# A change to a kernel

A Trainium2 kernel in raw Bass. Each change is traced through the code before it is run; then its result is given, and at the end why.

## The inputs

From the reference program:

~~~python
kernel_name = 'mk_metaformer_d1_conv_nhwc128_2e5e94'
_drawn_inputs = setup_inputs
def setup_inputs(seed: int = 0):
    np.random.seed(seed)
    _w = jnp.asarray
    def _rec_inputs():
        import jax
        import jax.numpy as jnp
        _gk = jax.random.key(seed)
        x = -0.000125 + 0.9999 * jax.random.normal(jax.random.fold_in(_gk, 1), (16, 128, 128, 128), jnp.float32)
        return x
    x = _rec_inputs()
    def _L0_conv_setup():
        import jax, jax.numpy as jnp
        import numpy as np
        DIM = 128
        WS = 4
        NUM_HEADS = 4
        key = jax.random.key(seed)
        k1, k2, k3, k4 = jax.random.split(key, 4)
        x = jax.random.normal(k1, (16, 128, 128, DIM), dtype=jnp.float32)
        w_qkv = jax.random.normal(k2, (DIM, 3 * DIM), dtype=jnp.float32) * (1.0 / np.sqrt(DIM))
        w_proj = jax.random.normal(k3, (DIM, DIM), dtype=jnp.float32) * (1.0 / np.sqrt(DIM))
        b_proj = jax.random.normal(k4, (DIM,), dtype=jnp.float32) * 0.01
        return {'x': x, 'w_qkv': w_qkv, 'w_proj': w_proj, 'b_proj': b_proj}
    _L0_conv_all = _L0_conv_setup()
    _L0_conv_in = {k: v for k, v in _L0_conv_all.items() if k in ('w_qkv', 'w_proj', 'b_proj', )}
    del _L0_conv_all
    def _L0_ffn_setup():
        import jax, jax.numpy as jnp
        import numpy as np
        B, S, D, E, H, O, K = (512, 2048, 128, 64, 512, 128, 8)
        key = jax.random.key(seed)
        k0, k1, k2, k3 = jax.random.split(key, 4)
        x = jax.random.normal(k0, (B, S, D), dtype=jnp.float32)
        gate_w = jax.random.normal(k1, (E, D), dtype=jnp.float32) * (1.0 / np.sqrt(D))
        gate_b = jnp.zeros((E,), dtype=jnp.float32)
        weight1 = jax.random.uniform(k2, (E, D + 1, H), dtype=jnp.float32, minval=-1.0, maxval=1.0) * (1.0 / np.sqrt(D + 1))
        weight2 = jax.random.uniform(k3, (E, H + 1, O), dtype=jnp.float32, minval=-1.0, maxval=1.0) * (1.0 / np.sqrt(H + 1))
        return {'x': x, 'gate_w': gate_w, 'gate_b': gate_b, 'weight1': weight1, 'weight2': weight2}
    _L0_ffn_all = _L0_ffn_setup()
    _L0_ffn_in = {k: v for k, v in _L0_ffn_all.items() if k in ('gate_w', 'gate_b', 'weight1', 'weight2', )}
    del _L0_ffn_all
    return {
        "x": x,
        "L0_conv_w_qkv": _L0_conv_in["w_qkv"],
        "L0_conv_w_proj": _L0_conv_in["w_proj"],
        "L0_conv_b_proj": _L0_conv_in["b_proj"],
        "L0_ffn_gate_w": _L0_ffn_in["gate_w"],
        "L0_ffn_gate_b": _L0_ffn_in["gate_b"],
        "L0_ffn_weight1": _L0_ffn_in["weight1"],
        "L0_ffn_weight2": _L0_ffn_in["weight2"],
    }
def setup_inputs(seed=0):
    import zlib
    import numpy as np
    out = dict(_drawn_inputs(seed))
    spreads = {'L0_ffn_gate_b': (0.0, 0.1)}
    factors = {'L0_conv_b_proj': 5.889,
     'L0_ffn_gate_w': 8.0,
     'L0_ffn_weight1': 8.0,
     'L0_ffn_weight2': 8.0}
    for name, (base, spread) in spreads.items():
        noise = np.random.default_rng([zlib.crc32(name.encode()), seed]).standard_normal(out[name].shape)
        drawn = base * np.exp(spread * noise) if base else spread * noise
        out[name] = jnp.asarray(drawn.astype(out[name].dtype))
    for name, factor in factors.items():
        out[name] = (out[name] * factor).astype(out[name].dtype)
    return out
~~~

## The kernel

This version passes the check below. Parts that the changes do not touch are left out, as marked.

~~~python
from contextlib import ExitStack
import concourse.bass as bass
from concourse import mybir
F32 = mybir.dt.float32
BF16 = mybir.dt.bfloat16
U32 = mybir.dt.uint32
ALU = mybir.AluOpType
ACT = mybir.ActivationFunctionType
# ... lines 9 to 15 stand in the diff
    HEADS = 4
    HD = C // HEADS
    J = 4
    BT = P * J
    S = HH * WW
    NBLK = B * S // BT
    CH = 8
    NCH = NBLK // CH
    QCH = NCH // B
    G = BT // 32
    K8 = 8
# ... lines 27 to 30 left out
    assert C == P and E == 64 and HID == 4 * P and BT == 4 * WW and NBLK == CH * NCH
    x_blk = x.rearrange("b h w c -> (b h w) c").rearrange("(n p j) c -> n p (j c)", p=P, j=J)
    out_rows = out.rearrange("b h w c -> (b h w) c")
    out_blk = out_rows.rearrange("(n p j) c -> n p (j c)", p=P, j=J)
    expert_dram = nc.dram_tensor("expert_rows", (B, E, C), F32, kind="Internal").ap()
    ctx = ExitStack()
    with ctx:
        def sb(name, shape, dt=F32):
            return ctx.enter_context(nc.sbuf_tensor(name, shape, dt))
        def sem(name):
            return ctx.enter_context(nc.semaphore(name))
        arena_a = sb("arena_a", [P, 8192])
        arena_b = sb("arena_b", [P, 8192])
        arena_c = sb("arena_c", [P, 4096])
        arena_d = sb("arena_d", [P, 2048])
        xin = [arena_d[:, 512 * i:512 * i + 512] for i in range(4)]
        xt = [arena_a[:, 512 * i:512 * i + 512] for i in range(8)]
        kbd = [arena_a[:, 4096 + 2048 * i:6144 + 2048 * i] for i in range(2)]
        pbd = [arena_b[:, 2048 * i:2048 * i + 2048] for i in range(2)]
        xn = [arena_b[:, 4096 + 512 * i:4608 + 512 * i] for i in range(2)]
        xnT = [arena_b[:, 5120 + 512 * i:5632 + 512 * i] for i in range(2)]
        qT = [arena_b[:, 6144 + 512 * i:6656 + 512 * i] for i in range(2)]
        kT = [arena_b[:, 7168 + 512 * i:7680 + 512 * i] for i in range(2)]
        v = [arena_c[:, 512 * i:512 * i + 512] for i in range(4)]
        pr = [arena_c[:, 2048 + 512 * i:2560 + 512 * i] for i in range(2)]
        pT = [arena_c[:, 3072 + 512 * i:3584 + 512 * i] for i in range(2)]
        gathered = arena_a[:, :].rearrange("p (n c) -> p n c", c=C)
        wsel = arena_b[:, :].rearrange("p (b n) -> p b n", b=PAIRS)
        onehot = arena_c[:, :].rearrange("p (n m) -> p n m", m=64)
        oT = [sb(f"oT{i}", [P, 512]) for i in range(2)]
# ... lines 61 to 67 stand in the diff
        gw_in = sb("gw_in", [E, C])
        gwT = sb("gwT", [P, E])
        gb2 = sb("gb2", [P, 1])
        ident = sb("ident", [P, P])
        mask_q = sb("mask_q", [P, P], BF16)
        mask_k = sb("mask_k", [P, 512], BF16)
# ... lines 74 to 85 left out
        mx = [sb(f"mx{i}", [P, G]) for i in range(2)]
        sm = [sb(f"sm{i}", [P, G]) for i in range(2)]
        rc = [sb(f"rc{i}", [P, G]) for i in range(2)]
        v8 = sb("v8", [P, 8])
        i8 = sb("i8", [P, 8], U32)
        negm = sb("negm", [P, 1])
        vals = sb("vals", [P, NCH * 8])
        toks = sb("toks", [P, NCH * 8])
        sums = sb("sums", [P, NCH])
        b1_in = sb("b1_in", [E, HID])
        b1T = sb("b1T", [P, J, E])
        b2_sb = sb("b2_sb", [P, C])
        w1r = sb("w1r", [P, RING, HID])
        w2r = sb("w2r", [P, RING, HID])
        bank = [ctx.enter_context(nc.psum_tensor(f"bank{i}", [P, 512], F32)) for i in range(8)]
        ps_x, ps_q, ps_k, ps_v, ps_s, ps_o, ps_y, ps_t = bank
        x_loaded = [sem(f"x_loaded{i}") for i in range(4)]
        stored = [sem(f"stored{i}") for i in range(8)]
        kbd_moved = [sem(f"kbd_moved{i}") for i in range(2)]
        pbd_moved = [sem(f"pbd_moved{i}") for i in range(2)]
# ... lines 106 to 110 left out
        exp_primed = sem("exp_primed")
# ... lines 112 to 122 left out
        xn_ready = sem("xn_ready")
        xb_ready = sem("xb_ready")
        x_turned = sem("x_turned")
        xnT_ready = sem("xnT_ready")
        k_done = sem("k_done")
        q_done = sem("q_done")
        v_done = sem("v_done")
        kT_ready = sem("kT_ready")
        qT_ready = sem("qT_ready")
        v_ready = sem("v_ready")
        scored = sem("scored")
        mx_ready = sem("mx_ready")
        shifted = sem("shifted")
        exp_done = sem("exp_done")
        sm_ready = sem("sm_ready")
        rc_ready = sem("rc_ready")
        p_normed = sem("p_normed")
        pT_ready = sem("pT_ready")
        pv_done = sem("pv_done")
        oT_ready = sem("oT_ready")
        y_done = sem("y_done")
        t_ready = sem("t_ready")
        tn_ready = sem("tn_ready")
        t_turned = sem("t_turned")
        tnT_ready = sem("tnT_ready")
        gate_done = sem("gate_done")
        l_ready = sem("l_ready")
# ... lines 150 to 155 stand in the diff
        w2_loaded = [sem(f"w2_loaded{i}") for i in range(RING)]
        biases_loaded = sem("biases_loaded")
        def slots(eng, step):
            for n in range(2 * CH):
# ... lines 160 to 168 stand in the diff
                if b // ring + 1 + more > 0:
                    eng.wait_ge(s[b % ring], per * (b // ring + 1 + more))
            else:
                off = 2 * CH + u - k
                c8 = n - (2 * CH + u)
                eng.wait_ge(s[off % ring], c8 * (per // ring) + per * (off // ring + 1 + more))
        def after(eng, s, value):
            if not isinstance(value, int) or value > 0:
                eng.wait_ge(s, value)
        def grouped(ap):
            return ap.rearrange("p (a g w) -> p a g w", a=16, w=2)
        def windows(ap):
            return ap.rearrange("p (g a w) -> p a g w", a=16, w=2)
        main = nc.Block()
        with main as block:
            @block.sync
            def _(sp):
                sp.dma_start(w_sb[:, :], w_qkv).then_inc(consts_loaded, 16)
                sp.dma_start(wp_sb[:, :], w_proj).then_inc(consts_loaded, 16)
                sp.dma_start(bp_sb[:, :], b_proj.rearrange("(a c) -> a c", a=1).to_broadcast([P, C]))\
                  .then_inc(consts_loaded, 16)
                sp.dma_start(gw_in[:, :], gate_w).then_inc(consts_loaded, 16)
                for h in range(2):
                    sp.dma_start(gb2[64 * h:64 * h + 64, :], gate_b.rearrange("(e a) -> e a", a=1))\
                      .then_inc(consts_loaded, 16)
                for b in range(2):
                    sp.dma_start(xin[b], x_blk[b]).then_inc(x_loaded[b], 16)
                sp.dma_start(b1_in[:, :], weight1[:, C, :]).then_inc(biases_loaded, 16)
                for h in range(2):
# ... lines 198 to 220 stand in the diff
                            sp.wait_ge(scored, n - QKV - 2 + 1)
                        after(sp, kT_ready, n - QKV + 1)
# ... lines 223 to 228 stand in the diff
                    for u in range(CH):
                        step(CH * c + (2 * CH + u), u, lambda k: True, None)
                for n in range(NBLK - CH, NBLK + CH):
                    step(n, n % CH, lambda k, n=n: 0 <= n - k < NBLK, None)
                    e = n - (NBLK - CH)
                    sp.dma_start(w1r[:, e, :], weight1[e, 0:C, :]).then_inc(w1_loaded[e], 16)
                    sp.dma_start(w2r[:, e, :], weight2[e, 0:HID, :].rearrange("(p a) o -> p (a o)", a=J))\
                      .then_inc(w2_loaded[e], 16)
                for i in range(8):
                    sp.wait_ge(stored[i], 16 * (NBLK // 8))
            @block.gpsimd
            def _(pool):
                pool.memset(ident[:, :], 0.0).then_inc(ident_zero, 1)
                pool.memset(arena_a[:, 4096:8192], 0.0).then_inc(zeroed, 1)
                pool.memset(arena_b[:, 0:4096], 0.0).then_inc(zeroed, 1)
# ... lines 244 to 246 left out
                pool.wait_ge(ident_zero, 1)
                pool.affine_select(out=ident[:, :], in_=ident[:, :], compare_op=ALU.not_equal, fill=1.0,
                                   base=0, pattern=[[-1, P]], channel_multiplier=1).then_inc(consts_set, 1)
                pool.wait_ge(consts_set, 4)
                pool.wait_ge(consts_loaded, 96)
                def step(n, u, has, chunk):
# ... lines 253 to 258 stand in the diff
                            pool.wait_ge(xn_ready, n - 2 + 1)
                        if has(LN2 + 2):
# ... lines 261 to 273 stand in the diff
                        if ln2:
                            pool.wait_ge(nmr_ready, n + 1)
                            if has(LN2 + 2):
                                pool.wait_ge(t_turned, n - LN2 - 2 + 1)
                        pool.wait_ge(rc_ready, n - SM + 1)
                        pool.tensor_tensor(b, b, rc[k][:, :].unsqueeze(2).to_broadcast([P, G, 32]), ALU.mult)\
                            .then_inc(p_normed, 1)
                    if ln2:
                        t = xt[(u - LN2) % 8]
                        k = (u - LN2) % 2
                        if not has(SM):
                            pool.wait_ge(nmr_ready, n + 1)
                            pool.wait_ge(t_turned, n - LN2 - 2 + 1)
                        for j in range(J):
                            ins = pool.tensor_scalar(tn[k][:, C * j:C * j + C], t[:, C * j:C * j + C],
                                                     rstd[i][:, 4 + j:5 + j], nmr[i][:, 4 + j:5 + j],
                                                     ALU.mult, ALU.add)
                        ins.then_inc(tn_ready, 1)
                slots(pool, step)
            @block.tensor
            def _(pe):
                pe.wait_ge(consts_set, 4)
                pe.wait_ge(consts_loaded, 96)
                pe.transpose(ps_t[:, 0:E], gw_in[:, :], ident[0:E, 0:E]).then_inc(gw_turned, 1)
                pe.wait_ge(gwT_ready, 1)
                pe.wait_ge(biases_loaded, 48)
                for a in range(J):
                    ins = pe.transpose(ps_x[:, E * a:E * a + E], b1_in[:, a::J], ident[0:E, 0:E])
                ins.then_inc(gw_turned, 1)
# ... lines 303 to 308 stand in the diff
                        for j in range(J):
# ... lines 310 to 321 stand in the diff
                        after(pe, oT_ready, n - PV)
                        pb = pbd[i].rearrange("p (g m) -> p g m", g=4)
                        vv = v[(u - PV) % 4]
                        for t in range(J):
                            for h in range(HEADS):
                                m = P * t + HD * h
# ... lines 328 to 345 stand in the diff
                                            w_sb[:, 2 * C:3 * C], start=True, stop=True)
                        ins.then_inc(v_done, 1)
                    if has(SC):
                        i = (u - SC) % 2
                        wait_uses(pe, kbd_moved, n, u, SC, 2, 64)
                        pe.wait_ge(qT_ready, n - SC + 1)
                        after(pe, shifted, n - SC)
                        pe.matmul(ps_s[:, :], mask_q[:, :], mask_k[:, :], start=True, stop=False,
                                  skip_group_check=True)
                        kk = kbd[i].rearrange("p (h m) -> p h m", h=HEADS)
                        for t in range(J):
                            for g in range(4):
                                m = 32 * (4 * t + g)
                                ins = pe.matmul(ps_s[32 * g:32 * g + 32, P * t:P * t + P], qT[i][:, m:m + 32],
                                                kk[:, :, m:m + 32], start=False, stop=(t == 3),
                                                skip_group_check=True)
                        ins.then_inc(scored, 1)
                    if has(PV):
                        pe.wait_ge(oT_ready, n - PV + 1)
                        after(pe, t_ready, n - PV)
                        for j in range(J):
                            ins = pe.matmul(ps_y[:, P * j:P * j + P], oT[(u - PV) % 2][:, P * j:P * j + P],
                                            wp_sb[:, :], start=True, stop=True)
                        ins.then_inc(y_done, 1)
                    if has(GATE):
                        pe.wait_ge(tnT_ready, n - GATE + 1)
                        for hf in range(2):
                            ins = pe.matmul(ps_t[64 * hf:64 * hf + 64, 0:256], gwT[:, :],
                                            tnT[(u - GATE) % 2][:, 256 * hf:256 * hf + 256], start=True, stop=True)
                        ins.then_inc(gate_done, 1)
                slots(pe, step)
# ... lines 377 to 383 stand in the diff
                nc.scalar.activation(gwT[:, :], ps_t[:, 0:E], ACT.Copy).then_inc(gwT_ready, 1)
                act.wait_ge(gw_turned, 2)
                nc.scalar.activation(b1T[:, :, :], ps_x[:, 0:J * E].rearrange("p (a e) -> p a e", a=J), ACT.Copy)\
# ... lines 387 to 418 stand in the diff
                        nc.scalar.activation(b, b, ACT.Exp, scale=SCALE).then_inc(exp_done, 1)
                    if has(GATE):
                        act.wait_ge(t_turned, n - GATE + 1)
                        if has(GATE + 2):
                            act.wait_ge(gate_done, n - GATE - 2 + 1)
                        nc.scalar.activation(
                            tnT[(u - GATE) % 2][:, :].rearrange("c (f p a) -> c a f p", f=2, a=2),
                            ps_t[:, :].rearrange("c (a f p) -> c a f p", a=2, f=2), ACT.Copy).then_inc(tnT_ready, 1)
                    if has(QKV):
                        i = (u - QKV) % 2
                        act.wait_ge(q_done, n - QKV + 1)
# ... lines 430 to 435 stand in the diff
                        nc.scalar.activation(v[(u - QKV) % 4], ps_v[:, :], ACT.Copy).then_inc(v_ready, 1)
                    if has(0):
                        i = u % 2
                        act.wait_ge(nmr_ready, n + 1)
                        if has(2):
                            act.wait_ge(x_turned, n - 2 + 1)
                        for j in range(J):
                            ins = nc.scalar.activation(xn[i][:, C * j:C * j + C], xin[u % 4][:, C * j:C * j + C],
# ... lines 444 to 453 stand in the diff
            def _(dve):
                dve.memset(mask_q[:, :].bitcast(U32), 0).then_inc(mask_zero, 1)
                dve.memset(mask_k[:, :].bitcast(U32), 0).then_inc(mask_zero, 1)
                dve.wait_ge(mask_zero, 2)
                for row in range(2):
# ... lines 459 to 462 left out
                dve.memset(half[64:128, :], 1.0).then_inc(half_set, 1)
                dve.wait_ge(half_set, 1)
                dve.sem_inc(chunk_kept, 1)
                dve.wait_ge(consts_set, 4)
                def step(n, u, has, chunk):
# ... lines 468 to 473 stand in the diff
                            dve.wait_ge(t_ready, n - LN2 + 1)
                            for j in range(J):
                                ins = dve.bn_stats(raw[i][:, 4 + j, :], xt[(u - LN2) % 8][:, C * j:C * j + C])
                        if ln1:
                            wait_uses(dve, x_loaded, n, u, 0, 4, 16)
                            for j in range(J):
                                ins = dve.bn_stats(raw[i][:, j, :], xin[u % 4][:, C * j:C * j + C])
# ... lines 481 to 483 left out
                        after(dve, nmr_ready, n - 1)
                        dve.tensor_tensor(mean2[i][:, lo:hi], r[:, lo:hi, 1], r[:, lo:hi, 4], ALU.add)
                        dve.tensor_tensor(mdiff[:, lo:hi], r[:, lo:hi, 1], r[:, lo:hi, 4], ALU.subtract)\
                           .then_inc(mdiff_ready, 1)
                        dve.tensor_tensor(csum[:, lo:hi], r[:, lo:hi, 2], r[:, lo:hi, 5], ALU.add)\
                           .then_inc(csum_ready, 1)
                        dve.wait_ge(mdiff_ready, n + 1)
                        dve.scalar_tensor_tensor(out=mdiff2[:, lo:hi], in0=mdiff[:, lo:hi], scalar=C / 4.0,
# ... lines 492 to 494 left out
                        dve.wait_ge(mdiff2_ready, n + 1)
                        dve.tensor_tensor(cvar[:, lo:hi], mdiff2[:, lo:hi], csum[:, lo:hi], ALU.add)\
                           .then_inc(cvar_ready, 1)
                        dve.wait_ge(cvar_ready, n + 1)
                        after(dve, rstd_ready, n - 1)
# ... lines 500 to 522 stand in the diff
                            dve.wait_ge(xn_ready, n - 2 + 1)
                        if has(LN2 + 2):
                            dve.wait_ge(tn_ready, n - LN2 - 2 + 1)
# ... lines 526 to 553 stand in the diff
                        dve.max_index(i8[:, :], v8[:, :], logits[:, :]).then_inc(i8_ready, 1)
                        dve.tensor_copy(vals[:, bass.ds(8 * chunk, 8)], v8[:, :])
                        dve.wait_ge(i8_ready, chunk + 1)
                        dve.tensor_scalar(toks[:, bass.ds(8 * chunk, 8)], i8[:, :], 2.0, half[:, 0:1],
                                          ALU.mult, ALU.add).then_inc(chunk_kept, 1)
                slots(dve, step)
# ... lines 560 to 566 stand in the diff
        rel_m = sb("rel_m", [P, PAIRS, 8])
        den = sb("den", [P, PAIRS])
        rden = sb("rden", [P, PAIRS])
        top_v = sb("top_v", [P, PAIRS, K8])
        top_i = sb("top_i", [P, PAIRS, K8], U32)
        top_f = sb("top_f", [P, 64])
# ... lines 573 to 585 left out
        pooled = tn[0], tn[1]
        pooledT = arena_c[:, 1024:2048].rearrange("p (b r e) -> p b r e", r=2, e=E)
        hid = oT
        rows_out = tnT
        tok_rows = logits[:, 0:1024]
        hits = logits[:, 1024:2048]
        outs = [arena_c[:, 2048 + 512 * i:2560 + 512 * i].rearrange("p (a o) -> p a o", a=J) for i in range(2)]
        expert_out = arena_c[:, 0:1024].rearrange("p (b c) -> p b c", c=C)
# ... lines 594 to 629 left out
        cm8 = cand_v[:, :, :, :].rearrange("p b f (q k) -> p b (f q) k", k=K8)[:, :, :, 0]
        with nc.Block() as block:
            @block.sync
            def _(sp):
                sp.wait_ge(based, 1)
                for par in range(2):
                    for hf in range(2):
                        d, s = slice(64 * par, 64 * par + 64), slice(64 * hf, 64 * hf + 64)
                        sp.dma_start(cand_v[d, :, hf, :],
                                     vals[s, :].rearrange("p (b r m) -> p b r m", r=2, m=4 * K8)[:, :, par, :])\
                          .then_inc(cands_moved, 16)
                        sp.dma_start(cand_t[d, :, hf, :],
                                     toks[s, :].rearrange("p (b r m) -> p b r m", r=2, m=4 * K8)[:, :, par, :])\
                          .then_inc(cands_moved, 16)
                        sp.dma_start(cand_s[d, :, hf, :],
                                     sums[s, :].rearrange("p (b r m) -> p b r m", r=2, m=4)[:, :, par, :])\
                          .then_inc(cands_moved, 16)
                for e in range(RING, E):
                    sp.wait_ge(o_done, (e - RING) // 8 + 1)
                    sp.dma_start(w1r[:, e % RING, :], weight1[e, 0:C, :]).then_inc(w1_loaded[e % RING], 16)
                    sp.dma_start(w2r[:, e % RING, :], weight2[e, 0:HID, :].rearrange("(p a) o -> p (a o)", a=J))\
                      .then_inc(w2_loaded[e % RING], 16)
                for i in range(2):
                    sp.wait_ge(o_stored[i], 128)
                for par in range(2):
                    sp.dma_start(expert_out[64 * par:64 * par + 64, :, :],
# ... lines 656 to 658 left out
            def _(pool):
                pool.iota(chunk_base[:, :, :], pattern=[[2 * 256 * CH, NCH], [0, K8]], base=0, channel_multiplier=0,
# ... lines 661 to 665 left out
                last = earlier[:, (K8 - 1) * P:]
# ... lines 667 to 669 left out
                for n in range(64):
                    pool.indirect_dma_start(gathered[:, n, :], None, out_rows,
                                            bass.IndirectOffsetOnAxis(ap=toku[:, n:n + 1], axis=0))\
# ... lines 673 to 675 left out
                for b in range(PAIRS):
                    for q in range(2):
# ... lines 678 to 680 left out
                        for k in range(4):
                            n = K8 * b + 4 * q + k
                            pool.indirect_dma_start(out_rows, bass.IndirectOffsetOnAxis(ap=put_u[:, n:n + 1], axis=0),
# ... lines 684 to 687 left out
            def _(dve):
# ... lines 689 to 695 left out
                t3 = toks[:, :].rearrange("p (c k) -> p c k", k=K8)
                dve.tensor_tensor(t3, t3, chunk_base[:, :, :], ALU.add).then_inc(based, 1)
                dve.wait_ge(cands_moved, 12 * 16)
                keep(dve.tensor_reduce(top_m[:, :], cv64, X, ALU.max))
                kept()
                dve.tensor_tensor(rel_m[:, :, :], cm8, top_m[:, :].unsqueeze(2).to_broadcast([P, PAIRS, 8]),
                                  ALU.subtract).then_inc(m_shift, 1)
# ... lines 703 to 712 left out
                keep(dve.tensor_tensor(onehot, iota64[:, :].unsqueeze(1).to_broadcast([P, 64, 64]),
                                       top_f[:, :].unsqueeze(2).to_broadcast([P, 64, 64]), ALU.is_equal))
                kept()
                for b in range(PAIRS):
                    o = onehot[:, K8 * b:K8 * b + K8, :]
                    ins = dve.tensor_tensor(o, o, ct64[:, b, :].unsqueeze(1).to_broadcast([P, K8, 64]), ALU.mult)
                keep(ins)
                kept()
                keep(dve.tensor_reduce(tokf[:, :], onehot, X, ALU.add))
# ... lines 722 to 724 left out
                dve.tensor_tensor(top_p[:, :].rearrange("p (b k) -> p b k", k=K8), tv,
                                  top_m[:, :].unsqueeze(2).to_broadcast([P, PAIRS, K8]), ALU.subtract)\
# ... lines 727 to 730 left out
                keep(dve.tensor_reduce(den[:, :], rel_m[:, :, :], X, ALU.add))
                kept()
                keep(dve.reciprocal(rden[:, :], den[:, :]))
                kept()
                dve.wait_ge(v_exp, 1)
                tp = top_p[:, :].rearrange("p (b k) -> p b k", k=K8)
                keep(dve.tensor_tensor(tp, tp, rden[:, :].unsqueeze(2).to_broadcast([P, PAIRS, K8]), ALU.mult))
# ... lines 738 to 747 left out
                dve.tensor_scalar(g_var[:, :], g_mv[:, :, 1], 1e-5, None, ALU.add).then_inc(g_var_ready, 1)
# ... lines 749 to 754 left out
                keep(dve.tensor_reduce(g_off[:, :], g_mean[:, :].rearrange("p (b k) -> p b k", k=K8), X, ALU.add))
                kept()
                for k in range(K8):
                    for b in range(PAIRS):
                        n = K8 * b + k
                        dst = pooled[b // 4][:, C * (b % 4):C * (b % 4) + C]
                        if k == 0:
                            ins = dve.tensor_scalar(dst, gathered[:, n, :], g_coef[:, n:n + 1], g_off[:, b:b + 1],
                                                    ALU.mult, ALU.add)
                        else:
                            ins = dve.scalar_tensor_tensor(out=dst, in0=gathered[:, n, :], scalar=g_coef[:, n:n + 1],
                                                           in1=dst, op0=ALU.mult, op1=ALU.add)
                    if k < K8 - 1:
# ... lines 768 to 770 left out
                def bias_hidden(g):
# ... lines 772 to 774 left out
                    dve.tensor_tensor(
                        hid[g % 2][:, :].rearrange("p (e a b) -> p e a b", e=8, a=J),
                        ps_h[g % 2][:, :].rearrange("p (e a b) -> p e a b", e=8, a=J),
                        b1T[:, :, 8 * g:8 * g + 8].rearrange("p a e -> p e a").unsqueeze(3)
                        .to_broadcast([P, 8, J, B]), ALU.add).then_inc(h_biased, 1)
                def select(b):
                    dve.wait_ge(tokr_copied, b + 1)
                    for k in range(K8):
# ... lines 783 to 810 left out
                for b in range(PAIRS):
                    for q in range(2):
# ... lines 813 to 815 left out
                        dve.tensor_tensor(rows, ps_r[q][:, :], rows, ALU.add).then_inc(rows_added, 1)
            @block.scalar
            def _(act):
                act.wait_ge(m_shift, 1)
                nc.scalar.activation(rel_m[:, :, :], rel_m[:, :, :], ACT.Exp).then_inc(m_exp, 1)
                act.wait_ge(v_shift, 1)
                nc.scalar.activation(top_p[:, :], top_p[:, :], ACT.Exp).then_inc(v_exp, 1)
                for q in range(2):
                    act.wait_ge(pooled_turned, q + 1)
                    nc.scalar.activation(pooledT[:, 4 * q:4 * q + 4, :, :].rearrange("p b r e -> p (b r e)"),
                                         ps_e[q][:, :], ACT.Copy).then_inc(pooledT_ready, 1)
# ... lines 827 to 833 left out
                for g in range(NE):
# ... lines 835 to 837 left out
                    if g % 2:
# ... lines 839 to 842 left out
                        for q in range(4):
                            nc.scalar.activation(outs[big % 2][32 * q:32 * q + B, :, :].rearrange("p a o -> p (a o)"),
                                                 ps_e[big % 2][32 * q:32 * q + B, :], ACT.Copy).then_inc(o_copied, 1)
# ... lines 846 to 926 left out
~~~

## The check

Each version is built for the chip and then run in the instruction-level simulator with its race detector on. The run must end, and the outputs must be finite and agree with the reference within bounds. A version can fail by a data race, a semaphore race, a deadlock, NaN or inf, wrong values, a read of memory that it has not written, or a refusal by the build. The simulator fills memory that was never written with NaN and refuses most reads of bytes that still belong to an earlier tile.

## Change 1, to the kernel above

~~~diff
--- before.py
+++ after.py
@@ -9,7 +9,7 @@
 X = mybir.AxisListType.X
 P = 128
 MASKED = -1e30
-XT, QKV, SC, SM, PT, PV, LN2, GATE = 1, 2, 3, 4, 5, 6, 7, 8
+XT, QKV, SC, SM, PT, PV, ADD, LN2, GATE = 1, 2, 3, 4, 5, 6, 7, 8, 9
 def metaformer_layer(nc, x, w_qkv, w_proj, b_proj, gate_w, gate_b, weight1, weight2, out):
     B, HH, WW, C = x.shape
     E, _, HID = weight1.shape
@@ -61,7 +61,7 @@
         tn = [sb(f"tn{i}", [P, 512]) for i in range(2)]
         tnT = [sb(f"tnT{i}", [P, 512]) for i in range(2)]
         logits = sb("logits", [P, CH * 256])
-        junk = sb("junk", [P, CH * 256], BF16)
+        early = sb("early", [P, 512])
         w_sb = sb("w_sb", [P, 3 * C])
         wp_sb = sb("wp_sb", [P, C])
         bp_sb = sb("bp_sb", [P, C])
@@ -150,6 +150,7 @@
         v8_ready = sem("v8_ready")
         i8_ready = sem("i8_ready")
         negm_ready = sem("negm_ready")
+        early_copied = sem("early_copied")
         chunk_kept = sem("chunk_kept")
         chunk_summed = sem("chunk_summed")
         w1_loaded = [sem(f"w1_loaded{i}") for i in range(RING)]
@@ -160,9 +161,9 @@
                 step(n, n % CH, lambda k, n=n: 0 <= n - k < NBLK, None)
             with eng.Fori(0, NCH - 2) as c:
                 for u in range(CH):
-                    step(CH * c + (2 * CH + u), u, lambda k: True, c if u < 2 else None)
-            for n in range(NBLK, NBLK + CH + 1):
-                step(n, n % CH, lambda k, n=n: 0 <= n - k < NBLK, n // CH - 2 if n % CH < 2 else None)
+                    step(CH * c + (2 * CH + u), u, lambda k: True, c)
+            for n in range(NBLK, NBLK + CH + 4):
+                step(n, n % CH, lambda k, n=n: 0 <= n - k < NBLK, n // CH - 2)
         def wait_uses(eng, s, n, u, k, ring, per, more=0):
             b = n - k
             if isinstance(b, int):
@@ -198,23 +199,15 @@
                     sp.dma_start(b2_sb[64 * h:64 * h + 64, :], weight2[:, HID, :]).then_inc(biases_loaded, 16)
                 sp.wait_ge(zeroed, 5)
                 def step(n, u, has, chunk):
-                    if has(LN2):
-                        after(sp, t_ready, n - LN2 + 1)
-                        sp.dma_start(out_blk[bass.ds(n - LN2, 1)].rearrange("a p c -> (a p) c"),
-                                     xt[(u - LN2) % 8]).then_inc(stored[(u - LN2) % 8], 16)
-                    if has(PT):
-                        i = (u - PT) % 2
-                        after(sp, pT_ready, n - PT + 1)
-                        if has(PT + 2):
-                            sp.wait_ge(pv_done, n - PT - 2 + 1)
-                        for g in range(4):
-                            sp.dma_start(pbd[i][32 * g:32 * g + 32, 512 * g:512 * g + 512],
-                                         pT[i][32 * g:32 * g + 32, :]).then_inc(pbd_moved[i], 16)
                     if has(-2):
                         if has(2):
                             sp.wait_ge(xb_ready, n - 2 + 1)
                         sp.dma_start(xin[(u + 2) % 4], x_blk[bass.ds(n + 2, 1)].rearrange("a p c -> (a p) c"))\
                           .then_inc(x_loaded[(u + 2) % 4], 16)
+                    if has(LN2):
+                        after(sp, t_ready, n - LN2 + 1)
+                        sp.dma_start(out_blk[bass.ds(n - LN2, 1)].rearrange("a p c -> (a p) c"),
+                                     xt[(u - LN2) % 8]).then_inc(stored[(u - LN2) % 8], 16)
                     if has(QKV):
                         i = (u - QKV) % 2
                         if has(QKV + 2):
@@ -223,6 +216,12 @@
                         for h in range(HEADS):
                             sp.dma_start(kbd[i][32 * h:32 * h + 32, 512 * h:512 * h + 512],
                                          kT[i][32 * h:32 * h + 32, :]).then_inc(kbd_moved[i], 16)
+                    if has(PT):
+                        i = (u - PT) % 2
+                        after(sp, pT_ready, n - PT + 1)
+                        for g in range(4):
+                            sp.dma_start(pbd[i][32 * g:32 * g + 32, 512 * g:512 * g + 512],
+                                         pT[i][32 * g:32 * g + 32, :]).then_inc(pbd_moved[i], 16)
                 for n in range(2 * CH):
                     step(n, n % CH, lambda k, n=n: 0 <= n - k < NBLK, None)
                 with sp.Fori(0, NCH - 3) as c:
@@ -253,6 +252,14 @@
                     ln1, ln2 = has(0), has(LN2)
                     lo, hi = (0 if ln1 else 4), (8 if ln2 else 4)
                     i = u % 2
+                    if has(XT):
+                        b = xt[(u - XT) % 8].rearrange("p (j c) -> p j c", j=J)
+                        if has(XT + 8):
+                            wait_uses(pool, stored, n, u, XT + 8, 8, 16)
+                            pool.wait_ge(tn_ready, n - XT - 8 + 1)
+                        pool.wait_ge(xn_ready, n - XT + 1)
+                        pool.tensor_tensor(b, xin[(u - XT) % 4].rearrange("p (j c) -> p j c", j=J), bp_sb[:, :].unsqueeze(1).to_broadcast([P, J, C]), ALU.add)\
+                            .then_inc(xb_ready, 1)
                     if ln1 or ln2:
                         pool.wait_ge(var_ready, n + 1)
                         if has(2):
@@ -261,13 +268,6 @@
                             pool.wait_ge(tn_ready, n - LN2 - 2 + 1)
                         pool.tensor_tensor(rstd[i][:, lo:hi], vareps[i][:, lo:hi], minus_half[:, lo:hi], ALU.pow)\
                             .then_inc(rstd_ready, 1)
-                    if has(XT):
-                        b = xt[(u - XT) % 8].rearrange("p (j c) -> p j c", j=J)
-                        if has(XT + 8):
-                            wait_uses(pool, stored, n, u, XT + 8, 8, 16)
-                        pool.wait_ge(xn_ready, n - XT + 1)
-                        pool.tensor_tensor(b, xin[(u - XT) % 4].rearrange("p (j c) -> p j c", j=J), bp_sb[:, :].unsqueeze(1).to_broadcast([P, J, C]), ALU.add)\
-                            .then_inc(xb_ready, 1)
                     if has(SM):
                         k = (u - SM) % 2
                         b = pr[k].rearrange("p (a m) -> p a m", m=32)
@@ -303,6 +303,12 @@
                 pe.wait_ge(gwT_ready, 2)
                 pe.wait_ge(zeroed, 5)
                 def step(n, u, has, chunk):
+                    if has(QKV):
+                        i = (u - QKV) % 2
+                        pe.wait_ge(xnT_ready, n - QKV + 1)
+                        after(pe, kT_ready, n - QKV)
+                        pe.matmul(ps_k[:, :], w_sb[:, C:2 * C], xnT[i][:, :], start=True, stop=True)\
+                          .then_inc(k_done, 1)
                     if has(XT):
                         pe.wait_ge(xn_ready, n - XT + 1)
                         after(pe, xnT_ready, n - XT)
@@ -310,12 +316,18 @@
                             ins = pe.transpose(ps_x[:, P * j:P * j + P], xn[(u - XT) % 2][:, P * j:P * j + P],
                                                ident[:, :])
                         ins.then_inc(x_turned, 1)
+                    if has(GATE):
+                        pe.wait_ge(tn_ready, n - GATE + 1)
+                        after(pe, l_ready, n - GATE)
+                        for j in range(J):
+                            ins = pe.transpose(ps_t[:, P * j:P * j + P], tn[(u - GATE) % 2][:, P * j:P * j + P],
+                                               ident[:, :])
+                        ins.then_inc(t_turned, 1)
                     if has(QKV):
                         i = (u - QKV) % 2
-                        pe.wait_ge(xnT_ready, n - QKV + 1)
-                        after(pe, kT_ready, n - QKV)
-                        pe.matmul(ps_k[:, :], w_sb[:, C:2 * C], xnT[i][:, :], start=True, stop=True)\
-                          .then_inc(k_done, 1)
+                        after(pe, qT_ready, n - QKV)
+                        pe.matmul(ps_q[:, :], w_sb[:, 0:C], xnT[i][:, :], start=True, stop=True)\
+                          .then_inc(q_done, 1)
                     if has(PV):
                         i = (u - PV) % 2
                         wait_uses(pe, pbd_moved, n, u, PV, 2, 64)
@@ -328,18 +340,8 @@
                                 ins = pe.matmul(ps_o[HD * h:HD * h + HD, P * t:P * t + P], vv[:, m:m + HD],
                                                 pb[:, :, m:m + 32], start=True, stop=True)
                         ins.then_inc(pv_done, 1)
-                    if has(GATE):
-                        pe.wait_ge(tn_ready, n - GATE + 1)
-                        after(pe, l_ready, n - GATE)
-                        for j in range(J):
-                            ins = pe.transpose(ps_t[:, P * j:P * j + P], tn[(u - GATE) % 2][:, P * j:P * j + P],
-                                               ident[:, :])
-                        ins.then_inc(t_turned, 1)
                     if has(QKV):
                         i = (u - QKV) % 2
-                        after(pe, qT_ready, n - QKV)
-                        pe.matmul(ps_q[:, :], w_sb[:, 0:C], xnT[i][:, :], start=True, stop=True)\
-                          .then_inc(q_done, 1)
                         after(pe, v_ready, n - QKV)
                         for t in range(J):
                             ins = pe.matmul(ps_v[:, P * t:P * t + P], xnT[i][:, P * t:P * t + P],
@@ -377,7 +379,7 @@
             @block.scalar
             def _(act):
                 act.wait_ge(consts_set, 4)
-                nc.scalar.activation(junk[:, 0:1], ident[:, 0:1], ACT.Exp).then_inc(exp_primed, 1)
+                nc.scalar.activation(early[:, 0:1], ident[:, 0:1], ACT.Exp).then_inc(exp_primed, 1)
                 act.wait_ge(exp_primed, 1)
                 act.sem_inc(chunk_summed, 1)
                 act.wait_ge(gw_turned, 1)
@@ -387,32 +389,31 @@
                     .then_inc(gwT_ready, 1)
                 act.wait_ge(gwT_ready, 2)
                 def step(n, u, has, chunk):
+                    if u == 4 and has(GATE + 3):
+                        act.wait_ge(l_ready, n - GATE - 2 + 1)
+                        if chunk is not None:
+                            act.wait_ge(chunk_summed, chunk + 2)
+                        nc.scalar.activation(logits[:, 0:512], early[:, :], ACT.Copy).then_inc(early_copied, 1)
                     if has(GATE + 1):
-                        act.wait_ge(gate_done, n - GATE - 1 + 1)
                         k = (u - GATE - 1) % CH
                         if k == 0 and chunk is not None:
-                            act.wait_ge(chunk_kept, chunk + 2)
-                            act.wait_ge(chunk_summed, chunk + 2)
-                        nc.scalar.activation(logits[:, 256 * k:256 * k + 256], ps_t[:, 0:256], ACT.Identity,
+                            act.wait_ge(early_copied, chunk + 1)
+                        act.wait_ge(gate_done, n - GATE - 1 + 1)
+                        place = early if k < 2 else logits
+                        nc.scalar.activation(place[:, 256 * k:256 * k + 256], ps_t[:, 0:256], ACT.Identity,
                                              bias=gb2[:, 0:1]).then_inc(l_ready, 1)
+                    if has(QKV):
+                        i = (u - QKV) % 2
+                        act.wait_ge(k_done, n - QKV + 1)
+                        if has(QKV + 2):
+                            wait_uses(act, kbd_moved, n, u, QKV + 2, 2, 64)
+                        nc.scalar.activation(kT[i], ps_k[:, :], ACT.Copy).then_inc(kT_ready, 1)
                     if has(XT):
                         act.wait_ge(x_turned, n - XT + 1)
                         if has(XT + 2):
                             act.wait_ge(v_done, n - XT - 2 + 1)
                         nc.scalar.activation(windows(xnT[(u - XT) % 2]), grouped(ps_x[:, :]), ACT.Copy)\
                             .then_inc(xnT_ready, 1)
-                    if has(QKV):
-                        i = (u - QKV) % 2
-                        act.wait_ge(k_done, n - QKV + 1)
-                        if has(QKV + 2):
-                            wait_uses(act, kbd_moved, n, u, QKV + 2, 2, 64)
-                        nc.scalar.activation(kT[i], ps_k[:, :], ACT.Copy).then_inc(kT_ready, 1)
-                    if has(PV):
-                        act.wait_ge(pv_done, n - PV + 1)
-                        if has(PV + 2):
-                            act.wait_ge(y_done, n - PV - 2 + 1)
-                        nc.scalar.activation(grouped(oT[(u - PV) % 2][:, :]), windows(ps_o[:, :]), ACT.Copy)\
-                            .then_inc(oT_ready, 1)
                     if has(SM):
                         act.wait_ge(shifted, n - SM + 1)
                         b = pr[(u - SM) % 2]
@@ -430,6 +431,13 @@
                         if has(QKV + 2):
                             act.wait_ge(scored, n - QKV - 2 + 1)
                         nc.scalar.activation(qT[i], ps_q[:, :], ACT.Copy).then_inc(qT_ready, 1)
+                    if has(PV):
+                        act.wait_ge(pv_done, n - PV + 1)
+                        if has(PV + 2):
+                            act.wait_ge(y_done, n - PV - 2 + 1)
+                        nc.scalar.activation(grouped(oT[(u - PV) % 2][:, :]), windows(ps_o[:, :]), ACT.Copy)\
+                            .then_inc(oT_ready, 1)
+                    if has(QKV):
                         act.wait_ge(v_done, n - QKV + 1)
                         if has(QKV + 4):
                             act.wait_ge(pv_done, n - QKV - 4 + 1)
@@ -444,10 +452,11 @@
                                                        ACT.Identity, bias=nmr[i][:, j:j + 1],
                                                        scale=rstd[i][:, j:j + 1])
                         ins.then_inc(xn_ready, 1)
-                    if u == 0 and chunk is not None:
+                    if u == 3 and chunk is not None:
                         act.wait_ge(negm_ready, chunk + 1)
+                        act.wait_ge(chunk_kept, chunk + 2)
                         act.wait_ge(chunk_summed, chunk + 1)
-                        nc.scalar.activation(junk[:, :], logits[:, :], ACT.Exp, bias=negm[:, 0:1],
+                        nc.scalar.activation(logits[:, :], logits[:, :], ACT.Exp, bias=negm[:, 0:1],
                                              accum_out=sums[:, bass.ds(chunk, 1)]).then_inc(chunk_summed, 1)
                 slots(act, step)
             @block.vector
@@ -468,6 +477,17 @@
                     i = u % 2
                     ln1, ln2 = has(0), has(LN2)
                     lo, hi = (0 if ln1 else 4), (8 if ln2 else 4)
+                    if has(SM):
+                        k = (u - SM) % 2
+                        s16 = ps_s[:, :].rearrange("p (a m) -> p a m", m=32)
+                        dve.wait_ge(scored, n - SM + 1)
+                        dve.tensor_reduce(mx[k][:, :], s16, X, ALU.max).then_inc(mx_ready, 1)
+                        dve.wait_ge(mx_ready, n - SM + 1)
+                        if has(SM + 2):
+                            dve.wait_ge(pT_ready, n - SM - 2 + 1)
+                        dve.tensor_tensor(pr[k].rearrange("p (a m) -> p a m", m=32), s16,
+                                          mx[k][:, :].unsqueeze(2).to_broadcast([P, G, 32]), ALU.subtract)\
+                           .then_inc(shifted, 1)
                     if ln1 or ln2:
                         after(dve, cvar_ready, n)
                         if ln2:
@@ -500,23 +520,31 @@
                         dve.scalar_tensor_tensor(out=vareps[i][:, lo:hi], in0=cvar[:, lo:hi], scalar=1.0 / C,
                                                  in1=eps8[:, lo:hi], op0=ALU.mult, op1=ALU.add)\
                            .then_inc(var_ready, 1)
+                    if has(ADD):
+                        dve.wait_ge(xb_ready, n - ADD + 1)
+                        dve.wait_ge(y_done, n - ADD + 1)
+                        b = xt[(u - ADD) % 8]
+                        dve.tensor_tensor(b, ps_y[:, :], b, ALU.add).then_inc(t_ready, 1)
                     if has(PT):
                         k = (u - PT) % 2
                         dve.wait_ge(p_normed, n - PT + 1)
                         if has(PT + 2):
                             wait_uses(dve, pbd_moved, n, u, PT + 2, 2, 64)
+                            dve.wait_ge(pv_done, n - PT - 2 + 1)
                         dve.transpose(pT[k], pr[k]).then_inc(pT_ready, 1)
                     if has(SM):
                         k = (u - SM) % 2
-                        s16 = ps_s[:, :].rearrange("p (a m) -> p a m", m=32)
-                        dve.wait_ge(scored, n - SM + 1)
-                        dve.tensor_reduce(mx[k][:, :], s16, X, ALU.max).then_inc(mx_ready, 1)
-                        dve.wait_ge(mx_ready, n - SM + 1)
+                        dve.wait_ge(exp_done, n - SM + 1)
+                        dve.tensor_reduce(sm[k][:, :], pr[k].rearrange("p (a m) -> p a m", m=32), X, ALU.add)\
+                           .then_inc(sm_ready, 1)
+                        dve.wait_ge(sm_ready, n - SM + 1)
                         if has(SM + 2):
-                            dve.wait_ge(pT_ready, n - SM - 2 + 1)
-                        dve.tensor_tensor(pr[k].rearrange("p (a m) -> p a m", m=32), s16,
-                                          mx[k][:, :].unsqueeze(2).to_broadcast([P, G, 32]), ALU.subtract)\
-                           .then_inc(shifted, 1)
+                            dve.wait_ge(p_normed, n - SM - 2 + 1)
+                        dve.reciprocal(rc[k][:, :], sm[k][:, :]).then_inc(rc_ready, 1)
+                    if u == 1 and chunk is not None:
+                        dve.wait_ge(l_ready, CH * chunk + CH)
+                        dve.wait_ge(early_copied, chunk + 1)
+                        dve.wait_ge(chunk_kept, chunk + 1)
                     if ln1 or ln2:
                         dve.wait_ge(rstd_ready, n + 1)
                         if has(2):
@@ -526,28 +554,9 @@
                         dve.scalar_tensor_tensor(out=nmr[i][:, lo:hi], in0=mean2[i][:, lo:hi], scalar=-0.5,
                                                  in1=rstd[i][:, lo:hi], op0=ALU.mult, op1=ALU.mult)\
                            .then_inc(nmr_ready, 1)
-                    if has(SM):
-                        k = (u - SM) % 2
-                        dve.wait_ge(exp_done, n - SM + 1)
-                        dve.tensor_reduce(sm[k][:, :], pr[k].rearrange("p (a m) -> p a m", m=32), X, ALU.add)\
-                           .then_inc(sm_ready, 1)
-                        dve.wait_ge(sm_ready, n - SM + 1)
-                        if has(SM + 2):
-                            dve.wait_ge(p_normed, n - SM - 2 + 1)
-                        dve.reciprocal(rc[k][:, :], sm[k][:, :]).then_inc(rc_ready, 1)
-                    if has(PV):
-                        dve.wait_ge(xb_ready, n - PV + 1)
-                        if u == 0 and chunk is not None:
-                            dve.wait_ge(l_ready, CH * chunk + CH)
-                            dve.wait_ge(chunk_kept, chunk + 1)
-                        dve.wait_ge(y_done, n - PV + 1)
-                        b = xt[(u - PV) % 8]
-                        dve.tensor_tensor(b, ps_y[:, :], b, ALU.add).then_inc(t_ready, 1)
-                    if u == 0 and chunk is not None:
-                        if not has(PV):
-                            dve.wait_ge(l_ready, CH * chunk + CH)
-                            dve.wait_ge(chunk_kept, chunk + 1)
+                    if u == 1 and chunk is not None:
                         dve.max(v8[:, :], logits[:, :]).then_inc(v8_ready, 1)
+                    if u == 2 and chunk is not None:
                         dve.wait_ge(v8_ready, chunk + 1)
                         dve.wait_ge(chunk_summed, chunk + 1)
                         dve.tensor_scalar(negm[:, :], v8[:, 0:1], -1.0, None, ALU.mult).then_inc(negm_ready, 1)
@@ -560,7 +569,7 @@
         cand_v, cand_t = (arena_d[:, 512 * i:512 * i + 512].rearrange("p (b f m) -> p b f m", b=PAIRS, f=2)
                           for i in range(2))
         cand_s = sb("cand_s", [P, PAIRS, 2, 4])
-        chunk_base = sb("chunk_base", [P, NCH, K8])
+        chunk_base = arena_b[:, 0:NCH * K8].rearrange("p (c k) -> p c k", k=K8)
         iota64 = sb("iota64", [P, 64])
         earlier = arena_d[:, 1024:2048]
         top_m = sb("top_m", [P, PAIRS])
~~~

### Trace

1. Hunks in order.
   - Stages: ADD=7 is new, LN2 becomes 8 and GATE 9.
   - `junk` goes and `early` [P,512] F32 arrives, with semaphore `early_copied`.
   - `slots` passes `chunk` at every u, and the tail runs to NBLK+CH+4.
   - SP: the xin load comes first, pbd moves last and loses its `pv_done` wait.
   - Pool: XT moves to the front and gains a `tn_ready` wait.
   - PE: order of K, X-transpose, GATE-transpose, Q, PV, V.
   - ACT: `early` and its copy, kT before xnT, oT after qT, exp in place at u==3.
   - DVE: shift first, ADD its own stage, max at u==1, index at u==2.
   - `chunk_base` becomes a view of `arena_b[:, 0:512]`.

2. Trip counts. NBLK = 16·128·128/512 = 512 and NCH = 64. The prologue is n=0..15, the loop has c=0..61 (n=16..511), and the tail is n=512..523. Block 511 passes GATE at n=520 and its logits at n=521. The tail's chunk is 62 for n=512..519 and 63 for 520..523. Chunk 63 has max at 521, index at 522, exp at 523, so nothing is cut off. SP's own range ends at 519, exactly LN2's last block 511 (519−8).

3. Logits placement. `k = (u - GATE - 1) % CH` is (u−2)%8, so block 8c lands at n=8c+10 with k=0, u=2. k=0 and 1 go to `early[:, 0:512]`, k=2..7 to `logits[:, 512:2048]` at u=4,5,6,7,0,1. The copy at u==4 has n=8c+12 and waits `l_ready` ≥ n−10 = 8c+2, both early blocks. First trip: n=12, value 2. Middle: n=20 (c=1), value 10. Last: n=516, value 506. The copy fills columns 0:512, so all 2048 columns are written.

4. Can `early` be overwritten before its copy? At n=18, chunk=0, k==0 waits `early_copied` ≥ 1, the copy of n=12. At n=514, chunk=62 asks for 63; copies of chunks 0..62 are 63. The priming write to `early[:, 0:1]` is closed by `act.wait_ge(exp_primed, 1)`.

5. Can new logits overwrite old ones still being read? DVE's max at u==1 waits `l_ready` 8c+8 and `early_copied` c+1. Index work at u==2 ends in `chunk_kept`, which starts at 1 and becomes c+2. In that interval ACT writes only `early`. The in-place exp waits `chunk_kept` ≥ chunk+2 and `negm_ready` ≥ chunk+1. The next copy at u==4 waits `chunk_summed` ≥ chunk+2, which that exp supplies (start 1, plus c+1 exps). At n=12 chunk is None, and no exp has run yet. The k=2 write follows that wait in the same queue. These orders hold through semaphores, not issue order.

6. Does in-place exp lose values needed later? The max, index and vals are taken beforehand, and `accum_out` still receives the sum. In the printed second block `logits` serves as scratch `tok_rows` and `hits`; their writing lines are left out. The output was formerly BF16 junk, and the accumulator adds fp32 results, so the sum is unchanged.

7. The `pv_done` wait removed from SP. SP writes pbd for block n−5 over block n−7. DVE's PT now has `dve.wait_ge(pv_done, n - PT - 2 + 1)` before the transpose that increments `pT_ready`, and SP waits that value. PE's reads of block n−7 therefore precede the DMA. The guard has(PT+2) is the same.

8. The xt ring. Block b is written at b+1, added at b+7, read by statistics, store and `tn` at b+8, and overwritten at b+9. Pool XT at step n overwrites block n−9: `wait_uses(... stored ... XT + 8 ...)` covers the store, and `tn_ready` ≥ n−8 covers Pool's own read. Each `tn` waited for `nmr_ready`, which covers DVE's bn_stats. In the loop at u=0, off=7 gives stored[7] ≥ 16c+16; at c=0 that is block 7's first store, correct.

9. The ADD stage. At step n DVE waits `y_done` for block n−7, made by PE at n−1; `xb_ready` for that block came at n−6. PE's next ps_y write waits `t_ready` n−6, which this ADD supplies. bn_stats reads block n−8 after `t_ready` n−7. SP stores the same block after the same value.

10. PE banks. K waits `kT_ready` n−2, X-transpose `xnT_ready` n−1, Q `qT_ready` n−2, V `v_ready` n−2, PV `oT_ready` n−6, each the evacuation of the prior block. ps_t: the GATE transpose waits `l_ready` n−9 (gate result of block n−10 read), and the gate matmul waits `tnT_ready` n−8. No pair of engines meets in a bank unordered. `tn` is rewritten after `t_turned` ≥ n−9, the transpose of block n−10 at PE step n−1.

11. ACT buffers. xnT's rewrite waits `v_done` of block n−3; the Trainium skill states that matmuls complete in program order, so the earlier K and Q reads are done too. oT waits `y_done` of n−8, v waits `pv_done` of n−6, qT waits `scored` of n−4, kT waits `kbd_moved` of n−4. Each is the previous user of its slot.

12. Is there a cycle within step n? DVE's shift needs PE n−1. ACT's l needs PE n−1. PE's K and X need ACT n−1; its GATE transpose needs ACT's l of n; its SC needs DVE's shift of n. ACT's exp needs PE's K and X plus that shift; DVE's sum needs that exp. DVE's ADD needs PE n−1 and PE's y needs that ADD. DVE's var precedes Pool's rstd, and nmr follows it. Pool's normalise needs rc and nmr. ACT's xn needs nmr. SP's first wait is `xb_ready` from Pool n−1. At u==1 DVE waits for ACT's l of the same step, which stands before any ACT wait on DVE n. At u==4 ACT waits for its exp of the preceding step, fed by DVE u==2. All edges point forward.

13. DVE's SM moved ahead of PT. The shift writes pr of block n−4 over block n−6, after `pT_ready` ≥ n−5, the transpose of step n−1. PT reads the other pr slot. rc waits `p_normed` of block n−6.

14. `chunk_base` in arena_b columns 0:512: 64·8 = 512 F32 columns, shape [P,64,8] unchanged. pbd was there in the first block; PE waited all its moves. `wsel` overlays it in the second block. The add of `chunk_base` to `t3` comes early in DVE's stream and `select`, the likely writer of `wsel`, waits `tokr_copied` far later. The lines that write `wsel` are left out. Space falls: 4 KiB of junk and 2 KiB of chunk_base go, 2 KiB of early comes.

15. Weighing. No printed line leaves an access unordered, a count short, or a cycle. The riskiest new access is the in-place exp over `logits`, closed by `act.wait_ge(chunk_kept, chunk + 2)` in front and the `chunk_summed` wait at u==4 behind. The remaining doubt is the unprinted use of `wsel` over `chunk_base`. The forecast is a pass.

Verdict before the run: it passes the check (chance of passing: 87 in 100).

### Result

The version passed the check.

## Why change 1 passed

A near version failed with a data race:

~~~text
RaceCondition: Single-core race (core 0)
WRITE(arena_a) without proper synchronization with prior op READ(arena_a) which is Pool instruction #35, but this WRITE is only synchronized with Pool instructions through #33.
Prior Instruction I-751 :  PL TensorScalarPtr out=[dt.float32@tn0_set:[[512, 128], [1, 128]]] in=[dt.float32@arena_a_set:[[8192, 128], [1, 128]], dt.float32@rstd0_set+4:[[8, 128], [1, 1]], dt.float32@nmr0_set+4:[[8, 128], [1, 1]]] op0=AluOpType.mult reverse0=False op1=AluOpType.add reverse1=False apply_transpose=False is_tensor_scalar_addr=False is_scalar_tensor_tensor=False is_tensor_tensor_scan=False negate_second_output=False 
[cut]
~~~

From that version to this one:

~~~diff
--- before.py
+++ after.py
@@ -257,4 +257,5 @@
                         if has(XT + 8):
                             wait_uses(pool, stored, n, u, XT + 8, 8, 16)
+                            pool.wait_ge(tn_ready, n - XT - 8 + 1)
                         pool.wait_ge(xn_ready, n - XT + 1)
                         pool.tensor_tensor(b, xin[(u - XT) % 4].rearrange("p (j c) -> p j c", j=J), bp_sb[:, :].unsqueeze(1).to_broadcast([P, J, C]), ALU.add)\
~~~

The break sits in reuse of the xt ring. With `LN2` = 8, Pool reads block b from `xt[(u - LN2) % 8]` at step b+8, and Pool's XT add for block b+8 overwrites that slot at step b+9. In the old order XT stood after `pool.wait_ge(tn_ready, n - LN2 - 2 + 1)`; with `LN2` = 7 that asked for n−8, covering block n−9, exactly the one overwritten. The change breaks this twice: XT now stands ahead of that wait, and with `LN2` = 8 the same wait asks only for n−9, covering block n−10.

`pool.wait_ge(tn_ready, n - XT - 8 + 1)` restores n−8. Without it the near version failed: the message names the prior read as a TensorScalarPtr from `arena_a` into `tn0`, with `rstd0` and `nmr0`. Its columns fit `xt[0]`, so it is likely block 0 at step 8, and the unnamed write is likely XT of block 8 at step 9. The `stored` wait covers the DMA's read, but not Pool's own `tn` read of that block.

The deciding rule is inferred from the message, which leaves the write unnamed, and from the one added line, which stands just before Pool's XT add: the checker does not take Pool's issue order as ordering a read before a later Pool write ("only synchronized with Pool instructions through #33").

On a chip. No chip run of this version is shown, and a pass in the simulator leaves that open.

The trace in hindsight. The forecast was right. Step 8 decided it: it listed statistics, store and `tn` as readers of block n−9 and closed the last with `tn_ready` ≥ n−8, the line the near version lacks. Recounted: `early_copied` reaches 63 before n=514, `l_ready` 506 at n=516, chunk 63 ends at 523, and `stored[7]` ≥ 16c+16 hold. Step 15 ranked the in-place exp as riskiest; the near run shows the xt reuse failing, while no run tests removal of the exp's waits. Steps 6 and 14 rested on left-out lines for `tok_rows`, `hits` and `wsel`, with "likely writer" a guess; the pass settles those for the checker only.

To carry over. When a ring writer moves ahead of other waits on its own Pool queue, or a reader's stage shifts, recompute which wait covers the slot's last read, including a read by Pool itself: here the old covering wait then stood after the write and one block short.
